# A change to a kernel

A Trainium2 kernel in raw Bass. Each change is traced through the code before it is run; then its result is given, and at the end why.

## The inputs

From the reference program:

~~~python
kernel_name = 'mk_adaln_ffn_d2_seqx_r4_9e93fd'
~~~

The reference program's inputs, by name, type and shape:

~~~text
x: float32 [32, 64, 1024]
cond_128: float32 [32, 128]
fside_S_0: float32 [64]
L0_cond_W0: float32 [128, 128]
L0_cond_b0: float32 [128]
L0_cond_W1: float32 [128, 128]
L0_cond_b1: float32 [128]
L0_cond_W2: float32 [128, 8]
L0_cond_b2: float32 [8]
L0_cond_weight: float32 [8, 64, 64, 1]
L0_cond_bias_k: float32 [8, 64]
L0_ffn_gate: float32 [8, 16]
L0_ffn_kernel: float32 [1024, 1024]
L0_ffn_bias: float32 [1024]
L0_ffn_lora_A: float32 [16, 32, 1024]
L0_ffn_lora_B: float32 [16, 1024, 32]
L0_ffn_lora_A_shared: float32 [32, 1024]
L0_ffn_lora_B_shared: float32 [1024, 32]
L1_cond_weight: float32 [64, 16, 9]
L1_cond_c_weight: float32 [64, 128]
L1_ffn_w12: float32 [2048, 1024]
L1_ffn_b12: float32 [2048]
L1_ffn_w3: float32 [1024, 1024]
L1_ffn_b3: float32 [1024]
~~~

## The kernel

This version passes the check below. Parts that the changes do not touch are left out, as marked.

~~~python
import numpy as np
import concourse.bass as bass
from concourse import mybir
from contextlib import ExitStack
F32 = mybir.dt.float32
F32R = mybir.dt.float32r
ALU = mybir.AluOpType
ACT = mybir.ActivationFunctionType
AX = mybir.AxisListType
P = 128
NB, NC, NL = 32, 64, 1024
ROWS = NB * NC
TILES = ROWS // P
KT = NL // P
HALF = 512
NE, ND = 8, 128
NG, ROWS_G = 8, ROWS // 8
TG = ROWS_G // P
NLORA, RANK = 16, 32
OC = 4
NPART = NC // OC
OCT, R8 = 4, 8
PH, BLK = 8, NL // 8
CG, GRP, TAPS = 16, 4, 9
# ... lines 25 to 27 left out
def layered_kernel(nc, x, cond, fside, c0_w0, c0_b0, c0_w1, c0_b1, c0_w2, c0_b2, c0_weight, c0_bias_k,
# ... lines 29 to 42 left out
    with ctx:
        BASE = -(-nc.sbuf_base // 64) * 64
        def at(name, shape, kb, dt=F32):
            return nc.alloc_sbuf_tensor_at(name, shape, dt, offset=BASE + int(kb * 1024))
        def sem(name):
            return ctx.enter_context(nc.semaphore(name))
        wk_hi = at("wk_hi", [P, KT, NL], 0, F32R)
        wk_lo = at("wk_lo", [P, KT, NL], 32, F32R)
        NA = (NG + 1) * RANK
        la_hi = at("la_hi", [P, KT, NA], 64, F32R)
        la_lo = at("la_lo", [P, KT, NA], 73, F32R)
# ... lines 54 to 64 left out
        y_f = [at(f"y_f{s}", [P, HALF], 152.25 + 2 * s) for s in range(2)]
        z_1 = [at(f"z_1{s}", [P, ROWS_G], 156.25 + s, F32R) for s in range(2)]
        lb_1 = [at(f"lb_1{s}", [P, NL], 158.25 + 4 * s, F32R) for s in range(2)]
        lb_2 = [at(f"lb_2{s}", [P, NL], 182.25 + 4 * s, F32R) for s in range(2)]
        y_bias = at("y_bias", [P, ROWS], 166.25)
        mix = at("mix", [P, TILES, P], 174.25)
        c_bias = at("c_bias", [P, ROWS], 182.25)
        taps = at("taps", [P, GRP, 2, P], 190.25)
        f_bias = at("f_bias", [P, NL], 194.25)
        ident = at("ident", [P, P], 198.25)
# ... lines 75 to 85 stand in the diff
        w9_raw = at("w9_raw", [NC, CG, TAPS], 137.5)
        cw_raw = at("cw_raw", [NC, ND], 138.25)
        lbs_t = at("lbs_t", [RANK, NL], 158.25)
        lbs_c = [at("lbs_hi", [RANK, NL], 170.25), at("lbs_lo", [RANK, NL], 158.25)]
        sel = at("sel", [NLORA, P], 190.25)
        yb_r, ones = at("yb_r", [P, HALF // 2], 155.25), at("ones", [P, P], 157.25)
        las_raw = at("las_raw", [RANK, NL], 186.25)
        small = iter(range(int(182.25 * 32), int(186.25 * 32)))
        def tiny(name, shape):
            k = next(small)
            for _ in range(-(-4 * int(np.prod(shape[1:])) // 32) - 1):
                next(small)
            return at(name, shape, k / 32)
        w0_s, w1_s = at("w0_s", [P, P], 138.75), at("w1_s", [P, P], 139.25)
        emb_s, emb_t = tiny("emb_s", [NB, ND]), tiny("emb_t", [ND, NB])
        cw_t, biask_s = tiny("cw_t", [ND, NC]), tiny("biask_s", [P, NC])
        fside_s = tiny("fside_s", [NB, NC])
        yb_c, cb_c = tiny("yb_c", [NB, NC]), tiny("cb_c", [NB, NC])
        h1_s, h2_s = tiny("h1_s", [P, NB]), tiny("h2_s", [P, NB])
        gate_c, warm = tiny("gate_c", [P, NG]), tiny("warm", [P, 1])
# ... lines 106 to 111 stand in the diff
        cf = [at(f"cf{n}", [P, 8, 256], k) for n, k in enumerate(SLOT_KB)]
        cr = [at(f"cr{n}", [P, 8, 256], k, F32R) for n, k in enumerate(SLOT_KB)]
        x8 = [at(f"x8_{s}", [P, 2 * GRP, BLK + 1], 128 + 4.03125 * s) for s in range(6)]
        c_st = [at(f"c_st{s}", [P, 256], 194.25 + s) for s in range(4)]
        Af = [at(f"w_a_f{s}", [P, 2, PH, P], k) for s, k in enumerate((128, 152.25))]
        Alo = [at(f"w_a_lo{s}", [P, 2, PH, P], k, F32R) for s, k in enumerate((128, 152.25))]
        Sf = [at(f"w_s_f{s}", [P, 4, 4, P], k) for s, k in enumerate((136, 160.25))]
        Slo = [at(f"w_s_lo{s}", [P, 4, 4, P], k, F32R) for s, k in enumerate((136, 160.25))]
        Shi = [at(f"w_s_hi{s}", [P, 4, 4, P], k, F32R) for s, k in enumerate((144, 168.25))]
        Ahi = [at(f"w_a_hi{s}", [P, 12, P], k, F32R) for s, k in enumerate((182.25, 176.25))]
        raw2 = at("w_a_raw", [P, 2, PH, P], 24)
        raw_first = [at(f"raw_first{s}", [P, NL], 64 + 4 * s) for s in range(2)]
        s1 = [at(f"s1_{s}", [P, HALF], (190.25, 188.25)[s]) for s in range(2)]
        s2 = [at(f"s2_{s}", [P, HALF], (192.25, 194.25)[s]) for s in range(2)]
# ... lines 126 to 128 left out
        QH = KT // 2
# ... lines 130 to 149 left out
        ps = ctx.enter_context(nc.psum_tensor("ps", [P, 8 * HALF], F32))
        def bank(n, k=1):
            return ps[:, n * HALF:(n + k) * HALF]
        cond_in = sem("cond_in")
        mlp_in = sem("mlp_in")
        biask_in = sem("biask_in")
        small_in = sem("small_in")
        gate_in, la_in, las_in = sem("gate_in"), sem("la_in"), sem("las_in")
        expert_in, fbias_in, b12_in = sem("expert_in"), sem("fbias_in"), sem("b12_in")
# ... lines 159 to 164 left out
        consts_made = sem("consts_made")
        mix_zeroed, wpad_zeroed = sem("mix_zeroed"), sem("wpad_zeroed")
        setup_chain = sem("setup_chain")
        cond_t, emb_taken = sem("cond_t"), sem("emb_taken")
        gate_mm, gate_taken = sem("gate_mm"), sem("gate_taken")
# ... lines 170 to 179 stand in the diff
        wpad_made, taps_mm, taps_made = sem("wpad_made"), sem("taps_mm"), sem("taps_made")
        las_mm, las_hi_made, las_lo_made = sem("las_mm"), sem("las_hi_made"), sem("las_lo_made")
        gate_made = sem("gate_made")
        lbs_turned, lbs_made = sem("lbs_turned"), sem("lbs_made")
        lb_hi_made = sem("lb_hi_made")
        lora_mm = sem("lora_mm")
        lora_taken = sem("lora_taken")
        la_hi_made = sem("la_hi_made")
# ... lines 188 to 194 stand in the diff
        y_taken = sem("y_taken")
        y_hi_made, y_lo_made = sem("y_hi_made"), sem("y_lo_made")
        z_mm, z_hi_made, z_taken = sem("z_mm"), sem("z_hi_made"), sem("z_taken")
# ... lines 198 to 226 left out
        res_loaded = [sem(f"res_loaded{s}") for s in range(2)]
        o_mm = sem("o_mm")
        out_made = sem("out_made")
# ... lines 230 to 236 stand in the diff
        def raw_of(k):
            return k if k < RAW_LBS else k + 1
        def wait_slot(eng, n):
            if n in POOL_WK:
# ... lines 241 to 247 stand in the diff
        LO_A, HI_A = dict(zip(PRODUCTS, (12, 13, 4, 6, 8, 10, 0))), dict(zip(PRODUCTS, (1, 3, 5, 7, 9, 11, 2)))
        LO_B, HI_B = dict(zip(PRODUCTS, (14, 1, 5, 16, 4, 12, 8))), dict(zip(PRODUCTS, (13, 9, 6, 7, 15, 10, 11)))
        W_BLOCK = list(range(NJ)) + [7, 6, 0, 1, 2, 3, 4, 5]
        def unit_set(u):
            return 1 - u % 2 if u < HALF_UNITS else u % 2
        def prep_set(n):
# ... lines 254 to 268 stand in the diff
            eng.wait_ge(lb_shared, 64)
            eng.wait_ge(lora_taken, 4 + pair + 3)
            for odd in range(2):
                k = R8 * (2 * pair + odd)
                for hl, dst in ((0, lb_1[0][k:k + R8, :]), (0, lb_1[0][RANK + k:RANK + k + R8, :]),
                                (0, lb_2[0][k:k + R8, :]), (1, lb_2[0][RANK + k:RANK + k + R8, :])):
                    eng.dma_start(dst.bitcast(F32), lb_c[hl][pair][64 * odd:64 * odd + R8, :]).then_inc(lb_loaded[0], 16)
        block = ctx.enter_context(nc.Block())
        @block.sync
        def _(sp):
            def load_raw(n, src, rows=P):
                if n >= 4:
                    wait_slot(sp, n - 4)
                sp.dma_start(raw[n % 4][0:rows, :], src).then_inc(raw_in[n % 4], 16)
# ... lines 283 to 321 stand in the diff
            load_wk(7)
            sp.wait_ge(lbs_made, 2)
            for dst, hl in ((lb_1[0][64:96, :], 0), (lb_1[0][96:128, :], 0)):
                sp.dma_start(dst.bitcast(F32), lbs_c[hl][:, :]).then_inc(lb_shared, 16)
            for hl in range(2):
                sp.dma_start(lb_dram[NG, hl], lbs_c[hl][:, :]).then_inc(lbs_stored, 16)
            sp.wait_ge(cb_stored, 16)
            for dst, hl in ((lb_2[0][64:96, :], 0), (lb_2[0][96:128, :], 1)):
                sp.dma_start(dst.bitcast(F32), lbs_c[hl][:, :]).then_inc(lb_shared, 16)
            wait_slot(sp, raw_of(KT - 2))
            load_x(3, 3)
            sp.wait_ge(taps_mm, 1)
            load_x(2, 2)
# ... lines 335 to 337 left out
            sp.dma_start(y_bias[:, QUART:], bias_dram[0, QUART:].partition_broadcast(P)).then_inc(bias_rest_loaded, 16)
            first_group_lb(sp, 0)
            wait_slot(sp, raw_of(7))
            sp.dma_start(b3_s[:, :], b3.partition_broadcast(P)).then_inc(b3_in, 16)
            sp.wait_ge(lora_taken, N_LORA)
            for pair in range(2):
                for hl in range(2):
                    for odd in range(2):
                        sp.dma_start(lb_w[hl, odd, pair], lb_c[hl][pair][64 * odd:64 * odd + 64, :]).then_inc(lb_stored[pair], 16)
# ... lines 347 to 356 left out
            def load_lb(s, src, top):
                for n in range(2):
                    sp.dma_start(lb_1[s][top + n * RANK:top + (n + 1) * RANK, :].bitcast(F32),
                                 src[0:RANK, :]).then_inc(lb_loaded[s], 16)
                sp.dma_start(lb_2[s][top:top + 2 * RANK, :].bitcast(F32), src).then_inc(lb_loaded[s], 16)
# ... lines 362 to 562 left out
        def _(pool):
            pool.memset(ident[:, :], 0.0).then_inc(consts_made, 1)
            pool.wait_ge(consts_made, 1)
            pool.affine_select(out=ident[:, :], in_=ident[:, :], compare_op=ALU.not_equal, fill=1.0,
                               base=0, pattern=[[-1, P]], channel_multiplier=1).then_inc(consts_made, 1)
            pool.memset(sel[:, :], 0.0).then_inc(consts_made, 1)
            pool.wait_ge(consts_made, 3)
            sel_v = sel[:, :].rearrange("n (a r) -> n a r", r=R8)
# ... lines 571 to 578 stand in the diff
            pool.memset(mix[:, :, :], 0.0).then_inc(mix_zeroed, 1)
            def gather_la(g, s):
                for src, c0 in ((la_hi, 0), (la_lo, RANK)):
                    ins = pool.tensor_copy(la_g[s][:, :, c0:c0 + RANK], src[:, :, ds(g * RANK, RANK)].bitcast(F32))
                ins.then_inc(la_gathered, 1)
            for k in POOL_WK:
                pool.wait_ge(wk_hi_made, k + 1)
                pool.tensor_tensor(wk_lo[:, k, :], raw[k % 4][:, :], wk_hi[:, k, :], ALU.subtract).then_inc(wk_lo_pool, 1)
            pool.wait_ge(lbs_made, 1)
            pool.tensor_tensor(lbs_c[1][:, :].bitcast(F32R), lbs_t[:, :], lbs_c[0][:, :], ALU.subtract).then_inc(lbs_made, 1)
            pool.wait_ge(la_hi_made, 4)
            pool.wait_ge(lora_taken, 4)
            pool.wait_ge(lb_turned, 2)
            pool.wait_ge(las_hi_made, 1)
            pool.wait_ge(las_lo_made, 1)
# ... lines 594 to 603 left out
            pool.wait_ge(wk_lo_made, KT - len(POOL_WK))
# ... lines 605 to 621 left out
            for t in range(TILES - 4, TILES - 2):
# ... lines 623 to 627 left out
        def _(act):
            act.sem_inc(c_taken, 8)
            act.dma_start(w0_s[:, :], c0_w0).then_inc(cond_in, 16)
            with nc.allow_non_contiguous_dma(reason="a few columns of small arrays"):
# ... lines 632 to 640 stand in the diff
                               bank(LA_BANKS[n]).rearrange("p (a c) -> p a c", a=2), ACT.Copy).then_inc(la_hi_made, 1)
            act.wait_ge(cond_in, 48)
            act.wait_ge(h1_mm, 1)
# ... lines 644 to 649 left out
            def wk_hi_part(k):
                n = raw_of(k)
                act.wait_ge(raw_in[n % 4], 16 * (n // 4 + 1))
                act.activation(wk_hi[:, k, :], raw[n % 4][:, :], ACT.Copy).then_inc(wk_hi_made, 1)
            def split_y(t, s, a):
                act.wait_ge(u_mm, t + 1)
                for h in range(2):
                    act.wait_ge(y_taken, t * 2 + h + 1)
                    act.activation(y_hi[s][:, a, 4 * h:4 * h + 4, :].rearrange("p k r -> p (k r)"),
                                   y_f[h][:, :], ACT.Copy).then_inc(y_hi_made, 1)
# ... lines 660 to 686 stand in the diff
            wk_hi_part(4)
            la_hi_part(3)
            wk_hi_part(5)
            with nc.allow_non_contiguous_dma(reason="a few columns of small arrays"):
                act.dma_start(f_bias[:, :], f0_bias.partition_broadcast(P)).then_inc(fbias_in, 16)
            wk_hi_part(6)
            wk_hi_part(7)
# ... lines 694 to 710 left out
            def c_hi_part(f, hi):
                act.activation(cr[hi][:, :, :].rearrange("p b e -> p (b e)"), cf[f][:, :, :].rearrange("p b e -> p (b e)"),
                               ACT.Copy).then_inc(c_hi_made, 1)
            def a_hi(n, half):
                s = prep_set(n)
                if n < HALF_UNITS:
                    act.wait_ge(turned, 2 * n + half + 1)
                    src = Af[s]
                else:
                    act.wait_ge(a_in, 16 * (n - HALF_UNITS + 1))
                    src = raw2
                src, dst = (src[:, 0], Ahi[s][:, 0:8]) if half == 0 else (src[:, 1, 4:], Ahi[s][:, 8:])
                act.activation(dst, src, ACT.Copy).then_inc(w_hi_made, 1)
            def s_hi(n, part):
                s, two = prep_set(n), slice(2 * part, 2 * part + 2)
                act.wait_ge(ws_made, 4 * n + 3 + part)
                act.activation(Shi[s][:, two], Sf[s][:, two], ACT.Copy).then_inc(w_hi_made, 1)
# ... lines 728 to 734 left out
            act.wait_ge(r_stored[0], 16 * TILES // 2)
# ... lines 736 to 738 left out
            def part_copy(u, n):
# ... lines 740 to 748 left out
                act.activation((s1[u % 2], s2[u % 2], s3)[n][:, :], bank((x, x, y)[n]), ACT.Copy).then_inc(part_copied, 1)
# ... lines 750 to 783 left out
            act.wait_ge(c_taken, 8 + NB)
# ... lines 785 to 813 left out
            def w3_hi_part(n, done):
                act.wait_ge(w3_in[n], 16)
                act.wait_ge(g_mm, 7 * (GATE_UNITS - 1) + done)
                act.activation(W3_OPS[n][1][:, :, :], W3_OPS[n][0][:, :, :], ACT.Copy).then_inc(w3_hi_made, 1)
            def h_hi_part(u, s, loaded):
                act.wait_ge(h_loaded[s], loaded)
                act.activation(h_hi0[s][:, :, :], h_f[s][:, :, 0, :], ACT.Copy).then_inc(h_hi_made, 1)
                act.activation(h_hi1[s][:, :, :], h_f[s][:, QH:, 1, :], ACT.Copy).then_inc(h_hi_made, 1)
            def hs_hi_part(u, s):
                act.wait_ge(hs_made, u * 4 + 4)
                for n in range(2):
                    act.activation(hs_hi[s][:, 2 * n:2 * n + 2, :, :], hs_f[s][:, 2 * n:2 * n + 2, :, :], ACT.Copy).then_inc(h_hi_made, 1)
# ... lines 826 to 849 left out
        def _(dve):
            steps = [0]
            def link(ins):
                steps[0] += 1
                ins.then_inc(setup_chain, 1)
                dve.wait_ge(setup_chain, steps[0])
            dve.sem_inc(x1_made, 2)
            dve.sem_inc(h_made, 4)
            dve.wait_ge(consts_made, 2)
            for n, m in enumerate(m_r):
                src, w = (m_r[n - 1] if n else ident), m.shape[1]
# ... lines 861 to 871 stand in the diff
                                  la_hi[:, 2 * n:2 * n + 2, 0:NG * RANK], ALU.subtract).then_inc(lora_taken, 1)
            def wk_lo_part(k):
                dve.wait_ge(wk_hi_made, k + 1)
                dve.tensor_tensor(wk_lo[:, k, :], raw[raw_of(k) % 4][:, :], wk_hi[:, k, :], ALU.subtract).then_inc(wk_lo_made, 1)
                dve.wait_ge(wk_lo_made, k + 1 - len(POOL_WK))
                dve.sem_inc(raw_free, 1)
# ... lines 878 to 910 stand in the diff
                    if not first:
                        dve.wait_ge(y_lo_made, t * 2 + h - 1)
                    dve.tensor_tensor(y_f[h][:, :].rearrange("p (k r) -> p k r", r=P),
                                      bank(h).rearrange("p (k r) -> p k r", r=P),
                                      y_bias[:, ds(t * P, P)].unsqueeze(1).to_broadcast([P, 4, P]), ALU.add).then_inc(y_taken, 1)
            def y_rest(t, s, a):
                for h in range(2):
                    dve.wait_ge(y_hi_made, t * 2 + h + 1)
                    dve.tensor_tensor(y_lo[s][:, a, 4 * h:4 * h + 4, :].rearrange("p k r -> p (k r)"),
                                      y_f[h][:, :], y_hi[s][:, a, 4 * h:4 * h + 4, :].rearrange("p k r -> p (k r)"),
                                      ALU.subtract).then_inc(y_lo_made, 1)
            def take_y(t, s, a):
                add_bias(t)
                y_rest(t, s, a)
            def take_z(g, s, first=False):
# ... lines 926 to 931 left out
                for top in (0, 2 * RANK):
                    a, b = slice(top, top + RANK), slice(top + RANK, top + 2 * RANK)
                    dve.tensor_tensor(z_2[s][a, :], z[a, :], z_1[s][a, :], ALU.subtract)
                    last = dve.tensor_copy(z_2[s][b, :], z_1[s][a, :])
                last.then_inc(z_taken, 1)
            def take_x1(t, s):
                dve.wait_ge(u_mm, t + 5)
                dve.wait_ge(xb_made, t + 1)
# ... lines 940 to 970 stand in the diff
            dve.wait_ge(lbs_turned, 1)
            dve.sem_inc(raw_free, 1)
            la_lo_part(2)
            turn_lora_b(2)
            turn_lora_b(3)
            la_lo_part(3)
            dve.wait_ge(lora_mm, 4)
            wk_lo_part(4)
            turn_lora_b(0)
            turn_lora_b(1)
            wk_lo_part(5)
# ... lines 982 to 1028 left out
            def turn_w12(n, half):
                dve.wait_ge(w_in[half], 64 * (n + 1))
                dst = Af[prep_set(n)][:, half]
                dve.transpose(dst.rearrange("p q (m b) -> p q m b", m=4),
                              (raw if n else raw_first)[half][:, :].rearrange("p (m a q) -> p q m a", m=4, q=PH)).then_inc(turned, 1)
                dve.wait_ge(turned, 2 * n + half + 1)
                dve.sem_inc(w_free, 1)
            def weight_sums(n):
# ... lines 1037 to 1041 left out
                dve.tensor_tensor(s[:, 2], a11, a21, ALU.subtract).then_inc(ws_made, 1)
                dve.wait_ge(ws_made, 4 * n + 1)
                dve.tensor_tensor(s[:, 1], s[:, 0], a11, ALU.subtract).then_inc(ws_made, 1)
                dve.wait_ge(ws_made, 4 * n + 3)
                dve.tensor_tensor(s[:, 3], a12, s[:, 1], ALU.subtract).then_inc(ws_made, 1)
            def s_lo(n, part):
# ... lines 1048 to 1050 left out
                dve.tensor_tensor(Slo[s][:, two], Sf[s][:, two], Shi[s][:, two], ALU.subtract).then_inc(w_lo_made, 1)
            def a_lo(n, half):
# ... lines 1053 to 1056 left out
                src = Af[s] if n < HALF_UNITS else raw2
                if half == 0:
                    ins = dve.tensor_tensor(Alo[s][:, 0], src[:, 0], Ahi[s][:, 0:8], ALU.subtract)
                else:
                    ins = dve.tensor_tensor(Alo[s][:, 1, 4:], src[:, 1, 4:], Ahi[s][:, 8:], ALU.subtract)
# ... lines 1062 to 1072 left out
            def take_half(b, half, dst):
                src = bank(b % 8).rearrange("p (g q o) -> p q g o", g=GRP, q=PH)[:, 4 * half:4 * half + 4]
# ... lines 1075 to 1255 left out
            def h_lo_sums(u, s, n):
                dve.wait_ge(h_hi_made, u * 4 + 3 + n)
                part = slice(2 * n, 2 * n + 2)
                dve.tensor_tensor(hs_lo[s][:, part, :, :], hs_f[s][:, part, :, :], hs_hi[s][:, part, :, :],
                                  ALU.subtract).then_inc(h_lo_made, 1)
# ... lines 1261 to 1328 left out
        def _(pe):
            pe.sem_inc(u_mm, 4)
            def mm(o, l, r, start, stop):
                return pe.matmul(o, l, r, start=start, stop=stop)
            def products(o, l_hi, l_lo, r_hi, r_lo, first, last):
                for n, (l, r) in enumerate(((l_hi, r_hi), (l_hi, r_lo), (l_lo, r_hi))):
                    for dst, src in zip(o, r):
                        ins = mm(dst, l, src, first and n == 0, last and n == 2)
                return ins
            def la_result(n):
                dst = bank(LA_BANKS[n])
                for a in range(2):
                    cols = dst[:, a * ROWS_G:(a + 1) * ROWS_G].rearrange("p (g k r) -> p k g r", k=OCT, r=R8)
                    for k in range(OCT):
                        c0 = (2 * n + a) * P
                        last = mm(cols[:, k], la_raw[:, k, c0:c0 + P], gate_e[:, :, :].rearrange("p g r -> p (g r)"),
                                  True, True)
                last.then_inc(lora_mm, 1)
            pe.wait_ge(consts_made, 2)
            pe.wait_ge(cond_in, 48)
# ... lines 1349 to 1391 stand in the diff
                for half in range(2):
                    for q in range(PH):
                        k0 = 8 + 8 * half - q
                        last = pe.transpose(bank(6 + half)[:, q * NC:(q + 1) * NC],
                                            wpad[:, k0:k0 + PH, :].rearrange("o k c -> o (k c)"), ident[0:NC, 0:NC])
                last.then_inc(taps_mm, 1)
            def lb_result_mm(n):
                m = LB_ORDER[n]
                pe.wait_ge(lb_turned, 2 * (n // 2) + 2)
                dst = bank(LB_BANKS[n])
                for odd in range(2):
                    src = lb_t[:, 2 * (m % 2) + odd, 2 * (m // 2):2 * (m // 2) + 2].rearrange("p c q b -> p (c q b)")
                    last = mm(dst[64 * odd:64 * odd + 64, :], gate_e[:, :, :].rearrange("p g r -> p (g r)"), src,
                              True, True)
                last.then_inc(lora_mm, 1)
            def y_tile(t, slot, loaded, first=False):
                pe.wait_ge(x_loaded[slot], loaded)
                for h in range(2):
                    if not first:
                        pe.wait_ge(y_taken, t * 2 + h - 1)
                    for k in range(4):
                        c0 = (4 * h + k) * P
                        last = mm(bank(h)[:, k * P:(k + 1) * P], x_in[slot][:, c0:c0 + P],
                                  mix[:, ds(t, 1), :].rearrange("p a r -> p (a r)"), True, True)
                    last.then_inc(y_mm, 1)
            def z_group(g, s, first=False):
# ... lines 1418 to 1422 left out
                for k in range(KT):
                    mm(dst, la_g[s][:, k, :], y_hi[s][:, :, k, :], k == 0, False)
                    last = mm(dst, la_g[s][:, k, :], y_lo[s][:, :, k, :], False, k == KT - 1)
                last.then_inc(z_mm, 1)
# ... lines 1427 to 1440 left out
            def u_lora(dst, t, s, a, g):
                pe.wait_ge(z_taken, g + 1)
                rows = slice(a * P, (a + 1) * P)
                for z, b in ((z_1, lb_1), (z_2, lb_2)):
                    for half in range(2):
                        last = mm(dst[half], z[s][:, rows], b[s][:, half * HALF:(half + 1) * HALF], False, b is lb_2)
                last.then_inc(u_mm, 1)
            def first_u(a, k):
                pe.wait_ge(y_lo_made, 2 * a + 1 + k // 4)
                if k in POOL_WK:
                    pe.wait_ge(wk_lo_pool, k + 1)
# ... lines 1452 to 1482 stand in the diff
            for k in range(4, 8):
                dst, dst1 = first_u(0, k), first_u(1, k)
            pe.wait_ge(lora_taken, 4 + 3)
            z_group(0, 0, True)
            y_tile(2, 2, 16)
            y_tile(3, 3, 16)
            pe.wait_ge(lb_loaded[0], LB_FIRST[0])
            u_lora(dst, 0, 0, 0, 0)
            u_lora(dst1, 1, 0, 1, 0)
            pe.wait_ge(lora_taken, N_LORA)
# ... lines 1493 to 1516 left out
            def convolve(b):
                t = b // 2
                if b in (2, 4):
                    pe.wait_ge(x1_made, TILES + t)
# ... lines 1521 to 1523 left out
                for g in range(GRP):
                    src, dst = x8[t % 6][:, (b % 2) * GRP + g, :], bank(b % 8)[:, g * P:(g + 1) * P]
                    mm(dst, src[:, 0:BLK], taps[:, g, 0, :], True, False)
                    last = mm(dst, src[:, 1:BLK + 1], taps[:, g, 1, :], False, True)
                last.then_inc(conv_mm, 1)
            pe.wait_ge(y_taken, 2 * TILES)
            for b in range(NB):
                convolve(b)
            def gate_product(o, left, slots, name, first):
                lo, hi = slots[0][name], slots[1][name]
                for q in range(4):
                    (l_hi, l_lo), cols = left(q), slice(q * NC, (q + 1) * NC)
                    r_hi, r_lo = cr[hi][:, :, cols], cr[lo][:, :, cols]
                    for n, (l, r) in enumerate(((l_hi, r_hi), (l_hi, r_lo), (l_lo, r_hi))):
                        last = pe.matmul(o, l, r, start=first and q == 0 and n == 0, stop=q == 3 and n == 2,
                                         skip_group_check=True)
                last.then_inc(g_mm, 1)
            def gate_unit(u, s, par, slots, n=None, c_first=None):
# ... lines 1542 to 1569 left out
                if c_first == 0:
                    pe.wait_ge(c_taken, 8 + NB)
# ... lines 1572 to 1586 left out
            def out_product(o, left, right, first):
                for k in range(QH):
                    (l_hi, l_lo), (r_hi, r_lo) = left(k), (right[1][:, k, :], right[2][:, k, :])
                    for n, (l, r) in enumerate(((l_hi, r_hi), (l_hi, r_lo), (l_lo, r_hi))):
                        last = pe.matmul(o, l, r, start=first and k == 0 and n == 0, stop=k == QH - 1 and n == 2,
# ... lines 1592 to 1648 left out
~~~

## The check

Each version is built for the chip and then run in the instruction-level simulator with its race detector on. The run must end, and the outputs must be finite and agree with the reference within bounds. A version can fail by a data race, a semaphore race, a deadlock, NaN or inf, wrong values, a read of memory that it has not written, or a refusal by the build. The simulator fills memory that was never written with NaN and refuses most reads of bytes that still belong to an earlier tile.

## Change 1, to the kernel above

~~~diff
--- before.py
+++ after.py
@@ -75,11 +75,10 @@
         b12_s = at("b12_s", [P, 2, NJ], 198.75)
         gate_e = at("gate_e", [P, NG, R8], 199)
         raw = [at(f"raw{s}", [P, NL], k) for s, k in enumerate((199.75, 203.75, 90, 140))]
-        expert = at("expert", [P, OC * NC], 152.25)
-        att_s = at("att_s", [P, 4, 4, NB], 153.25)
+        expert = at("expert", [P, 4, NC], 152.25)
+        att_s = at("att_s", [P, 2, TILES, NPART], 153.25)
         la_raw = at("la_raw", [P, OCT, NL], 48)
         lb_t = at("lb_t", [P, OCT, 4, PH, 32], 112)
-        mix_t = at("mix_t", [P, 4 * OC, 2, NC], 144.25)
         lb_c = [[at(f"lb_c_{n}{pair}", [P, NL], k) for pair, k in enumerate(ks)]
                 for n, ks in (("hi", (162.25, 186.25)), ("lo", (90, 203.75)))]
         wpad = at("wpad", [NC, 24, CG], 136)
@@ -106,6 +105,7 @@
         m_r = [tiny(f"m{n}", [P, n]) for n in (64, 32, 16, 8)]
         w2_s, gate_t = tiny("w2_s", [P, NE]), tiny("gate_t", [NLORA, NG])
         b0_s, b1_s, b2_s = tiny("b0_s", [P, 1]), tiny("b1_s", [P, 1]), tiny("b2_s", [NB, NE])
+        att0 = tiny("att0", [P, NB])
         lg, ex, att = tiny("lg", [NB, NE]), tiny("ex", [NB, NE]), tiny("att", [NB, NE, NPART])
         nmax, esum, rsum = tiny("nmax", [NB, 1]), tiny("esum", [NB, 1]), tiny("rsum", [NB, 1])
         SLOT_KB = [8 * n for n in range(16)] + [199.75]
@@ -170,10 +170,10 @@
         h1_mm, h1_act, h2_mm, h2_act = sem("h1_mm"), sem("h1_act"), sem("h2_mm"), sem("h2_act")
         lg_mm, nmax_made, exp_made = sem("lg_mm"), sem("nmax_made"), sem("exp_made")
         att_made, att_mm, att_taken = sem("att_made"), sem("att_mm"), sem("att_taken")
-        part_mm, part_taken = sem("part_mm"), sem("part_taken")
-        mix_mm, mix_made = sem("mix_mm"), sem("mix_made")
+        part_mm = sem("part_mm")
+        mix_made, taps_in = sem("mix_made"), sem("taps_in")
         bias_mm, bias_made = sem("bias_mm"), sem("bias_made")
-        yb_spread, yb_mm, yb_made = sem("yb_spread"), sem("yb_mm"), sem("yb_made")
+        yb_spread, yb_made = sem("yb_spread"), sem("yb_made")
         yb_stored, cb_stored = sem("yb_stored"), sem("cb_stored")
         bias_rest_loaded = sem("bias_rest_loaded")
         c_bias_loaded = [sem(f"c_bias_loaded{s}") for s in range(2)]
@@ -188,7 +188,7 @@
         lb_shared = sem("lb_shared")
         lbs_stored, lb_stored = sem("lbs_stored"), [sem(f"lb_stored{n}") for n in range(2)]
         wk_hi_made, wk_lo_made, wk_lo_pool = sem("wk_hi_made"), sem("wk_lo_made"), sem("wk_lo_pool")
-        lb_in = [sem(f"lb_in{c}") for c in range(4)]
+        lb_in = [sem(f"lb_in{c}") for c in range(2)]
         lb_turned = sem("lb_turned")
         la_gathered = sem("la_gathered")
         y_mm = sem("y_mm")
@@ -230,7 +230,7 @@
         out_stored = [sem(f"out_stored{s}") for s in range(2)]
         OUT_BANK = {"x": 0, "y": 2, "w": 4}
         N_LORA = 8
-        LA_BANKS, LB_BANKS = (4, 5, 6, 7), (0, 1, 6, 7)
+        LA_BANKS, LB_BANKS, MIX_BANKS = (4, 5, 6, 7), (0, 1, 6, 7), (4, 5, 3, 1)
         RAW_LBS, QUART = 4, HALF // 2
         LB_ORDER = (2, 3, 0, 1)
         POOL_WK = (0,)
@@ -241,7 +241,7 @@
                 eng.wait_ge(wk_lo_pool, n + 1)
             else:
                 eng.wait_ge(raw_free, n + 1 - len(POOL_WK))
-        lb_raw = [at(f"lb_raw{s}", [P, NL], 144.25 + 4 * s) for s in range(2)] + [at(f"lb_raw{s}", [P, NL], 74 + 4 * s) for s in (2, 3)]
+        lb_raw = [at(f"lb_raw{s}", [P, 2 * NL], k) for s, k in enumerate((144.25, 82))]
         LB_FIRST, LB_NEXT = (256, 96), 48
         HALF_UNITS, GATE_UNITS, PREPS = NJ, 2 * NJ, 2 * NJ - 2
         PRODUCTS = ("b11", "b21", "t2", "t1", "t3", "b22", "t4")
@@ -254,15 +254,15 @@
             return 1 - n % 2 if n < HALF_UNITS else n % 2
         def block_of(u):
             return W_BLOCK[u]
-        def mix_result(a):
-            v = ps[a * NC:(a + 1) * NC, 4 * HALF:].rearrange("p (o c t a) -> p a t c o", o=4 * OC, c=4, a=2)
-            return v[:, a]
+        def mix_part(a, q):
+            return mix[a * NC:(a + 1) * NC, :, a * NC:(a + 1) * NC].rearrange("p t (o q) -> p q t o", q=4)[:, q]
+        def mix_result(a, q):
+            return bank(MIX_BANKS[q])[a * NC:(a + 1) * NC, 0:TILES * NPART].rearrange("p (t o) -> p t o", o=NPART)
         def lb_result(n):
             return bank(LB_BANKS[n]).rearrange("p (c q b) -> p c q b", c=2, q=PH)
         def lb_part(hl, n):
             m = LB_ORDER[n]
-            return (lb_c[hl][m % 2][:, :].rearrange("p (c b q) -> p c q b", c=4, q=PH)
-                    [:, 2 * (m // 2):2 * (m // 2) + 2])
+            return lb_c[hl][m % 2][:, :].rearrange("p (z b c q) -> p z c q b", z=2, c=2, q=PH)[:, m // 2]
         lb_w = lb_dram[0:NG].rearrange("g h (k o r) n -> h o k g r n", k=2, o=2)
         def first_group_lb(eng, pair):
             eng.wait_ge(lbs_stored, 32)
@@ -283,39 +283,36 @@
             sp.dma_start(emb_s[:, :], cond).then_inc(cond_in, 16)
             sp.dma_start(w1_s[:, :], c0_w1).then_inc(mlp_in, 16)
             sp.dma_start(w2_s[:, :], c0_w2).then_inc(mlp_in, 16)
-            sp.dma_start(expert[:, :], c0_weight.rearrange("k (c o) i a -> (k c) (o i a)", o=OC)).then_inc(expert_in, 16)
+            sp.dma_start(expert[:, :, :], c0_weight.rearrange("k (c q) i a -> (k c) q (i a)", q=4)).then_inc(expert_in, 16)
+            sp.dma_start(w9_raw[:, :, :], c1_weight).then_inc(taps_in, 16)
             with nc.allow_non_contiguous_dma(reason="a gate of 8 x 16"):
                 sp.dma_start(gate_t[:, :], f0_gate.rearrange("g n -> n g")).then_inc(gate_in, 16)
             def load_wk(k):
                 load_raw(raw_of(k), f0_kernel[k * P:(k + 1) * P, :])
             def load_x(t, k):
                 sp.dma_start(x_in[k][:, :], x_rows[ds(t * P, P), :]).then_inc(x_loaded[k], 16)
+            load_x(0, 0)
             load_wk(0)
-            load_x(0, 0)
+            load_x(1, 1)
             la_v = lora_a.rearrange("n (k r) i -> k n r i", k=OCT)
             for k in range(OCT):
                 sp.dma_start(la_raw[:, k, :], la_v[k]).then_inc(la_in, 16)
             load_wk(1)
-            load_x(1, 1)
             load_wk(2)
             load_wk(3)
             def store_bias(n, src, stored):
                 sp.wait_ge(bias_made, n + 1)
                 sp.dma_start(bias_dram[n].rearrange("(b o) -> b o", o=NC), src[:, :]).then_inc(stored, 16)
-            lb_v = lora_b.rearrange("(a n) (c b q) r -> c a b n (q r)", n=4, c=4, b=32)
-            def load_lora_b(c):
+            lb_v = lora_b.rearrange("(a n) (z b e) r -> z a b n (e r)", n=4, z=2, b=32)
+            def load_lora_b(z):
                 for a in range(4):
-                    sp.dma_start(lb_raw[c][32 * a:32 * a + 32, :].rearrange("b (n e) -> b n e", n=4),
-                                 lb_v[c, a]).then_inc(lb_in[c], 16)
-            sp.wait_ge(gate_mm, 1)
-            load_lora_b(2)
-            load_lora_b(3)
+                    sp.dma_start(lb_raw[z][32 * a:32 * a + 32, :].rearrange("b (n e) -> b n e", n=4),
+                                 lb_v[z, a]).then_inc(lb_in[z], 16)
+            load_lora_b(1)
             load_raw(RAW_LBS, lora_b_s.rearrange("(b o) r -> b (o r)", b=32), rows=32)
-            sp.wait_ge(mix_mm, 4)
-            load_lora_b(0)
-            load_lora_b(1)
             store_bias(0, yb_c, yb_stored)
             load_wk(4)
+            load_lora_b(0)
             load_wk(5)
             store_bias(1, cb_c, cb_stored)
             load_wk(6)
@@ -571,8 +568,7 @@
             pool.affine_select(out=sel_v, in_=sel_v, compare_op=ALU.not_equal, fill=1.0,
                                base=0, pattern=[[-1, NLORA], [0, R8]], channel_multiplier=1).then_inc(consts_made, 1)
             pool.dma_start(las_raw[:, :], lora_a_s).then_inc(las_in, 16)
-            for dst, src in ((cw_raw[:, :], c1_c_weight), (w9_raw[:, :, :], c1_weight),
-                             (fside_s[:, :], fside.partition_broadcast(NB))):
+            for dst, src in ((cw_raw[:, :], c1_c_weight), (fside_s[:, :], fside.partition_broadcast(NB))):
                 pool.dma_start(dst, src).then_inc(small_in, 16)
             pool.memset(ones[:, :], 1.0).then_inc(consts_made, 1)
             pool.memset(wpad[:, :, :], 0.0).then_inc(wpad_zeroed, 1)
@@ -632,9 +628,9 @@
                 act.dma_start(b0_s[:, :], c0_b0.rearrange("(p a) -> p a", a=1)).then_inc(cond_in, 16)
                 act.dma_start(b1_s[:, :], c0_b1.rearrange("(p a) -> p a", a=1)).then_inc(mlp_in, 16)
                 act.dma_start(b2_s[:, :], c0_b2.partition_broadcast(NB)).then_inc(mlp_in, 16)
-            act.dma_start(biask_s[:, :], c0_bias_k.unsqueeze(1).to_broadcast([NE, NPART, NC])).then_inc(biask_in, 16)
             act.wait_ge(consts_made, 2)
             act.activation(warm[:, :], ident[:, 0:1], ACT.Gelu)
+            act.dma_start(biask_s[:, :], c0_bias_k.unsqueeze(1).to_broadcast([NE, NPART, NC])).then_inc(biask_in, 16)
             def la_hi_part(n):
                 act.wait_ge(lora_mm, n + 1)
                 act.activation(la_hi[:, 2 * n:2 * n + 2, 0:NG * RANK],
@@ -660,27 +656,28 @@
             def lb_hi_part(n):
                 act.wait_ge(lora_mm, 4 + n + 1)
                 act.activation(lb_part(0, n).bitcast(F32R), lb_result(n), ACT.Copy).then_inc(lb_hi_made, 1)
+            act.wait_ge(las_mm, 1)
+            act.activation(la_hi[:, :, NG * RANK:], bank(2)[:, P:P + KT * RANK].rearrange("p (k r) -> p k r", r=RANK),
+                           ACT.Copy).then_inc(las_hi_made, 1)
             wk_hi_part(0)
             act.wait_ge(mix_zeroed, 1)
-            act.wait_ge(mix_mm, 4)
-            act.activation(mix[NC:, :, NC:].rearrange("p t (c o) -> p t c o", c=4), mix_result(1), ACT.Copy).then_inc(mix_made, 1)
-            act.wait_ge(yb_mm, 1)
-            act.activation(y_bias[:, 0:QUART], bank(3)[:, 0:QUART], ACT.Copy).then_inc(yb_made, 1)
-            wk_hi_part(1)
+            for q in range(4):
+                act.wait_ge(part_mm, q + 1)
+                act.activation(mix_part(1, q), mix_result(1, q), ACT.Copy).then_inc(mix_made, 1)
+            act.wait_ge(bias_mm, 1)
+            act.activation(y_bias[:, 0:QUART], bank(0)[:, QUART:2 * QUART], ACT.Copy).then_inc(yb_made, 1)
             split_y(0, 0, 0)
-            act.wait_ge(las_mm, 1)
-            act.activation(la_hi[:, :, NG * RANK:], bank(3)[:, 0:KT * RANK].rearrange("p (k r) -> p k r", r=RANK),
-                           ACT.Copy).then_inc(las_hi_made, 1)
-            wk_hi_part(2)
-            la_hi_part(0)
             act.wait_ge(taps_mm, 1)
             for half in range(2):
                 last = act.activation(taps[:, :, half, :].rearrange("p g (q o) -> p g q o", q=PH),
                                       bank(6 + half).rearrange("p (q g o) -> p g q o", q=PH, g=GRP), ACT.Copy)
             last.then_inc(taps_made, 1)
             split_y(1, 0, 1)
+            wk_hi_part(1)
+            la_hi_part(0)
+            wk_hi_part(2)
+            la_hi_part(1)
             wk_hi_part(3)
-            la_hi_part(1)
             act.wait_ge(lbs_turned, 1)
             act.activation(lbs_c[0][:, :].bitcast(F32R), lbs_t[:, :], ACT.Copy).then_inc(lbs_made, 1)
             la_hi_part(2)
@@ -861,11 +858,6 @@
                 link(dve.tensor_tensor(m[:, :], src[:, 0:w], src[:, w:2 * w], ALU.add))
             dve.wait_ge(cond_t, 1)
             dve.tensor_copy(emb_t[:, :], bank(0)[:, 0:NB]).then_inc(emb_taken, 1)
-            dve.wait_ge(gate_mm, 1)
-            dve.tensor_copy(gate_c[:, :], bank(1)[:, 0:NG]).then_inc(gate_taken, 1)
-            dve.wait_ge(gate_taken, 1)
-            dve.tensor_tensor(gate_e[:, :, :], gate_c[:, :].unsqueeze(2).to_broadcast([P, NG, R8]),
-                              m_r[-1][:, :].unsqueeze(1).to_broadcast([P, NG, R8]), ALU.mult).then_inc(gate_made, 1)
             def la_lo_part(n):
                 dve.wait_ge(la_hi_made, n + 1)
                 dve.tensor_tensor(la_lo[:, 2 * n:2 * n + 2, 0:NG * RANK], bank(LA_BANKS[n]).rearrange("p (a c) -> p a c", a=2),
@@ -878,33 +870,41 @@
             dve.wait_ge(lg_mm, 1)
             link(dve.tensor_tensor(lg[:, :], bank(0)[0:NB, 128:136], b2_s[:, :], ALU.add))
             dve.reduce_max(nmax[:, :], lg[:, :], AX.X, negate=True).then_inc(nmax_made, 1)
+            dve.wait_ge(wpad_zeroed, 1)
+            dve.wait_ge(taps_in, 16)
+            dve.tensor_copy(wpad[:, 8:8 + TAPS, :], w9_raw[:, :, :].rearrange("o c k -> o k c")).then_inc(wpad_made, 1)
             dve.wait_ge(exp_made, 1)
             link(dve.reciprocal(rsum[:, :], esum[:, :]))
             dve.tensor_scalar(att[:, :, :], ex[:, :].unsqueeze(2).to_broadcast([NB, NE, NPART]), rsum[:, :], None,
                               ALU.mult).then_inc(att_made, 1)
+            dve.wait_ge(gate_mm, 1)
+            dve.tensor_copy(gate_c[:, :], bank(1)[:, 0:NG]).then_inc(gate_taken, 1)
             dve.wait_ge(att_mm, 1)
-            dve.tensor_tensor(att_s[:, :, :, :], bank(0)[:, 160:160 + NB].unsqueeze(1).unsqueeze(1).to_broadcast([P, 4, 4, NB]),
-                              m_r[2][:, :].rearrange("p (c q) -> p q c", c=4).unsqueeze(3).to_broadcast([P, 4, 4, NB]),
+            dve.tensor_tensor(att_s[:, :, :, :],
+                              bank(0)[:, 160:160 + NB].rearrange("p (t a) -> p a t", a=2).unsqueeze(3).to_broadcast([P, 2, TILES, NPART]),
+                              m_r[2][:, :].unsqueeze(1).unsqueeze(1).to_broadcast([P, 2, TILES, NPART]),
                               ALU.mult).then_inc(att_taken, 1)
+            dve.tensor_scalar(att0[:, :], bank(0)[:, 160:160 + NB], m_r[2][:, 0:1], None, ALU.mult).then_inc(att_taken, 1)
             dve.wait_ge(biask_in, 16)
             dve.scalar_tensor_tensor(out=yb_r[:, :].rearrange("p (b o) -> p b o", o=NC),
                                      in0=bank(0)[:, 160:160 + QUART // NC].unsqueeze(2).to_broadcast([P, QUART // NC, NC]),
                                      scalar=m_r[2][:, 0:1],
                                      in1=biask_s[:, :].unsqueeze(1).to_broadcast([P, QUART // NC, NC]),
                                      op0=ALU.mult, op1=ALU.mult).then_inc(yb_spread, 1)
-            dve.wait_ge(wpad_zeroed, 1)
-            dve.wait_ge(small_in, 48)
-            dve.tensor_copy(wpad[:, 8:8 + TAPS, :], w9_raw[:, :, :].rearrange("o c k -> o k c")).then_inc(wpad_made, 1)
+            dve.wait_ge(gate_taken, 1)
+            dve.tensor_tensor(gate_e[:, :, :], gate_c[:, :].unsqueeze(2).to_broadcast([P, NG, R8]),
+                              m_r[-1][:, :].unsqueeze(1).to_broadcast([P, NG, R8]), ALU.mult).then_inc(gate_made, 1)
+            dve.wait_ge(las_mm, 1)
+            link(dve.tensor_copy(cw_t[:, :], bank(2)[:, 0:NC]))
+            dve.wait_ge(las_hi_made, 1)
+            dve.tensor_tensor(la_lo[:, :, NG * RANK:], bank(2)[:, P:P + KT * RANK].rearrange("p (k r) -> p k r", r=RANK),
+                              la_hi[:, :, NG * RANK:], ALU.subtract).then_inc(las_lo_made, 1)
+            dve.wait_ge(mix_zeroed, 1)
             for q in range(4):
                 dve.wait_ge(part_mm, q + 1)
-                dve.tensor_copy(mix_t[:, OC * q:OC * (q + 1), :, :],
-                                bank(4 + q)[:, 0:OC * NC].rearrange("p (o i) -> p o i", o=OC).unsqueeze(2)
-                                .to_broadcast([P, OC, 2, NC])).then_inc(part_taken, 1)
-            dve.wait_ge(mix_zeroed, 1)
-            dve.wait_ge(mix_mm, 4)
-            dve.tensor_copy(mix[0:NC, :, 0:NC].rearrange("p t (c o) -> p t c o", c=4), mix_result(0)).then_inc(mix_made, 1)
+                dve.tensor_copy(mix_part(0, q), mix_result(0, q)).then_inc(mix_made, 1)
             dve.wait_ge(bias_mm, 1)
-            dve.tensor_copy(yb_c[:, :], bank(0)[0:NB, 256:256 + NC]).then_inc(bias_made, 1)
+            dve.tensor_copy(yb_c[:, :], bank(0)[0:NB, 3 * NC:4 * NC]).then_inc(bias_made, 1)
             def add_bias(t, first=False):
                 for h in range(2):
                     dve.wait_ge(y_mm, t * 2 + h + 1)
@@ -940,31 +940,26 @@
                 dve.tensor_tensor(blocks(x1_t[s]), bank(2 + 2 * s, 2).rearrange("p (b h q) -> p h q b", h=2, q=4),
                                   blocks(x1_t[s]), ALU.add).then_inc(x1_made, 1)
             def turn_lora_b(c):
-                dve.wait_ge(lb_in[c], 64)
-                src = lb_raw[c][:, :].rearrange("p (n q k r) -> p k q n r", n=4, q=PH, k=OCT)
+                dve.wait_ge(lb_in[c // 2], 64)
+                src = lb_raw[c // 2][:, :].rearrange("p (n c q k r) -> p c k q n r", n=4, c=2, q=PH, k=OCT)
                 for k in range(OCT):
-                    last = dve.transpose(lb_t[:, k, c], src[:, k])
+                    last = dve.transpose(lb_t[:, k, c], src[:, c % 2, k])
                 last.then_inc(lb_turned, 1)
             def lb_lo_part(n):
                 dve.wait_ge(lb_hi_made, n + 1)
                 dve.tensor_tensor(lb_part(1, n).bitcast(F32R), lb_result(n), lb_part(0, n), ALU.subtract).then_inc(lora_taken, 1)
             dve.wait_ge(yb_made, 1)
             add_bias(0, True)
-            dve.wait_ge(las_mm, 1)
-            link(dve.tensor_copy(cw_t[:, :], bank(2)[:, 0:NC]))
             y_rest(0, 0, 0)
-            wk_lo_part(1)
-            dve.wait_ge(las_hi_made, 1)
-            dve.tensor_tensor(la_lo[:, :, NG * RANK:], bank(3)[:, 0:KT * RANK].rearrange("p (k r) -> p k r", r=RANK),
-                              la_hi[:, :, NG * RANK:], ALU.subtract).then_inc(las_lo_made, 1)
-            la_lo_part(0)
+            add_bias(1)
             dve.wait_ge(bias_mm, 2)
             dve.tensor_tensor(cb_c[:, :], bank(2)[0:NB, NC:2 * NC], fside_s[:, :], ALU.add).then_inc(bias_made, 1)
-            add_bias(1)
+            y_rest(1, 0, 1)
+            wk_lo_part(1)
+            la_lo_part(0)
             wk_lo_part(2)
-            y_rest(1, 0, 1)
+            la_lo_part(1)
             wk_lo_part(3)
-            la_lo_part(1)
             dve.wait_ge(raw_in[RAW_LBS % 4], 16 * (RAW_LBS // 4 + 1))
             dve.transpose(lbs_t[:, :].rearrange("p (b o q) -> p o q b", b=32, q=PH),
                           raw[RAW_LBS % 4][0:32, :].rearrange("p (o q r) -> p o q r", r=RANK, q=PH)).then_inc(lbs_turned, 1)
@@ -1349,43 +1344,22 @@
             pe.transpose(bank(0)[:, 0:NB], emb_s[:, :], ident[0:NB, 0:NB]).then_inc(cond_t, 1)
             pe.wait_ge(emb_taken, 1)
             mm(bank(0)[:, 64:96], w0_s[:, :], emb_t[:, :], True, True).then_inc(h1_mm, 1)
-            pe.wait_ge(consts_made, 4)
-            pe.wait_ge(gate_in, 16)
-            mm(bank(1)[:, 0:NG], sel[:, :], gate_t[:, :], True, True).then_inc(gate_mm, 1)
             pe.wait_ge(mlp_in, 64)
             pe.wait_ge(h1_act, 1)
             mm(bank(0)[:, 96:128], w1_s[:, :], h1_s[:, :], True, True).then_inc(h2_mm, 1)
             pe.wait_ge(h2_act, 1)
             mm(bank(0)[0:NB, 128:136], h2_s[:, :], w2_s[:, :], True, True).then_inc(lg_mm, 1)
-            pe.wait_ge(att_made, 1)
-            pe.transpose(bank(0)[:, 160:160 + NB], att[:, :, :].rearrange("b e c -> b (e c)"), ident[0:NB, 0:NB]).then_inc(att_mm, 1)
-            pe.wait_ge(att_taken, 1)
-            pe.wait_ge(expert_in, 16)
-            for q in range(4):
-                mm(bank(4 + q)[:, 0:OC * NC], att_s[:, q, :, :].rearrange("p c b -> p (c b)"), expert[:, :],
-                   True, True).then_inc(part_mm, 1)
-            for q in range(4):
-                pe.wait_ge(part_taken, q + 1)
-                for o in range(OC):
-                    last = pe.transpose(bank(4 + q)[:, o * P:(o + 1) * P],
-                                        mix_t[:, OC * q + o, :, :].rearrange("p d i -> p (d i)"), ident[:, :])
-                last.then_inc(mix_mm, 1)
-            pe.wait_ge(biask_in, 16)
-            pe.wait_ge(consts_made, 5)
-            pe.wait_ge(yb_spread, 1)
-            mm(bank(3)[:, 0:QUART], ones[:, :], yb_r[:, :], True, True).then_inc(yb_mm, 1)
-            mm(bank(0)[0:NB, 256:256 + NC], att_s[:, 0, 0, :], biask_s[:, :], True, True).then_inc(bias_mm, 1)
             def small_turns():
-                pe.wait_ge(small_in, 48)
+                pe.wait_ge(small_in, 32)
                 pe.wait_ge(las_in, 16)
-                pe.wait_ge(yb_made, 1)
                 pe.transpose(bank(2)[:, 0:NC], cw_raw[:, :], ident[0:NC, 0:NC])
                 for k in range(KT):
-                    last = pe.transpose(bank(3)[:, k * RANK:(k + 1) * RANK], las_raw[:, k * P:(k + 1) * P],
+                    last = pe.transpose(bank(2)[:, P + k * RANK:P + (k + 1) * RANK], las_raw[:, k * P:(k + 1) * P],
                                         ident[0:RANK, 0:RANK])
                 last.then_inc(las_mm, 1)
             def conv_bias():
                 pe.wait_ge(setup_chain, 7)
+                pe.wait_ge(las_lo_made, 1)
                 mm(bank(2)[0:NB, NC:2 * NC], emb_t[:, :], cw_t[:, :], True, True).then_inc(bias_mm, 1)
             def turn_taps():
                 pe.wait_ge(wpad_made, 1)
@@ -1452,31 +1426,51 @@
                 else:
                     pe.wait_ge(wk_lo_made, k + 1 - len(POOL_WK))
                 return u_step(k, 0, a)
-            pe.wait_ge(mix_made, 2)
+            pe.wait_ge(consts_made, 4)
+            pe.wait_ge(gate_in, 16)
+            mm(bank(1)[:, 0:NG], sel[:, :], gate_t[:, :], True, True).then_inc(gate_mm, 1)
+            small_turns()
+            pe.wait_ge(att_made, 1)
+            pe.transpose(bank(0)[:, 160:160 + NB], att[:, :, :].rearrange("b e c -> b (e c)"), ident[0:NB, 0:NB]).then_inc(att_mm, 1)
+            turn_taps()
+            pe.wait_ge(att_taken, 1)
+            pe.wait_ge(expert_in, 16)
+            pe.wait_ge(gate_taken, 1)
+            for q in range(4):
+                for a in range(2):
+                    last = mm(bank(MIX_BANKS[q])[a * NC:(a + 1) * NC, 0:TILES * NPART], expert[:, q, :],
+                              att_s[:, a, :, :].rearrange("p t o -> p (t o)"), True, True)
+                last.then_inc(part_mm, 1)
+            pe.wait_ge(biask_in, 16)
+            pe.wait_ge(consts_made, 5)
+            pe.wait_ge(yb_spread, 1)
+            pe.wait_ge(att_taken, 2)
+            mm(bank(0)[:, QUART:2 * QUART], ones[:, :], yb_r[:, :], True, True)
+            mm(bank(0)[0:NB, 3 * NC:4 * NC], att0[:, :], biask_s[:, :], True, True).then_inc(bias_mm, 1)
+            pe.wait_ge(mix_made, 8)
             pe.wait_ge(bias_made, 1)
+            pe.wait_ge(yb_made, 1)
             y_tile(0, 0, 16, True)
-            turn_taps()
-            small_turns()
+            y_tile(1, 1, 16)
+            conv_bias()
+            pe.wait_ge(bias_made, 2)
+            first_u(0, 0)
             pe.wait_ge(gate_made, 1)
             pe.wait_ge(la_in, 16 * OCT)
             la_result(0)
-            y_tile(1, 1, 16)
-            conv_bias()
             la_result(1)
-            pe.wait_ge(las_lo_made, 1)
-            pe.wait_ge(bias_made, 2)
-            first_u(0, 0)
             first_u(0, 1)
+            pe.wait_ge(lora_taken, 2)
+            first_u(1, 0)
+            first_u(1, 1)
             pe.wait_ge(taps_made, 1)
             la_result(2)
             first_u(0, 2)
+            first_u(1, 2)
             la_result(3)
-            pe.wait_ge(lora_taken, 2)
-            for k in range(3):
-                first_u(1, k)
+            dst, dst1 = first_u(0, 3), first_u(1, 3)
             lb_result_mm(0)
             lb_result_mm(1)
-            dst, dst1 = first_u(0, 3), first_u(1, 3)
             pe.wait_ge(lora_taken, 4)
             lb_result_mm(2)
             lb_result_mm(3)
~~~

### Trace

1. Hunks in order.
- Layout: `expert` [P,4,64], `att_s` [P,2,16,16], same sizes; `mix_t` gone; new tiny `att0`.
- Semaphores: `part_taken`, `mix_mm`, `yb_mm` gone; `taps_in` new; `lb_in` has two.
- `MIX_BANKS = (4, 5, 3, 1)`; `lb_raw` is two 8 KiB buffers at 144.25 and 82; new `mix_part`, `mix_result`, `lb_part` views.
- SP: loads reordered; waits on `gate_mm`, `mix_mm` removed.
- Pool: `small_in` ends at 32.
- ACT, DVE, PE: mix built directly from `expert`; `las` result moved to bank 2, `y_bias` result to bank 0; order changed.

2. Space for `tiny`. `small` holds 128 slots of 32 B. emb_s 16, emb_t 4, cw_t 8, biask_s 8, fside_s 8, yb_c 8, cb_c 8, h1_s 4, h2_s 4, gate_c 1, warm 1 make 70. m_r 8+4+2+1 = 15 gives 85. w2_s, gate_t, b0_s, b1_s, b2_s give 90. att0 4 gives 94. lg, ex 96, att (512 B) 112, three scalars 115. It fits.

3. `lb_raw[1]` spans 82 to 90 KiB. `la_lo` is 8×288×4 = 9216 B from 73, ending at 82; `raw[2]` starts at 90. No printed tensor overlaps, so the `gate_mm` wait is not needed by printed lines. The old `lb_raw3` lay at 86 to 90 and `lb_raw2` at 82 to 86: the same bytes. `lb_raw[0]` spans 144.25 to 152.25, where only the removed `mix_t` lived among printed names. Lines 54 to 64 are left out.

4. Counts. `small_in`: two DMAs, 32; PE waits 32. `setup_chain`: four m_r links, lg 5, reciprocal 6, cw_t 7; `conv_bias` waits 7. `att_taken`: att_s 1, att0 2. `mix_made`: 4 from ACT plus 4 from DVE, PE waits the full 8. `bias_mm`: 1 after att0 matmul, 2 in `conv_bias`. `lb_in[z]`: four DMAs, 64. `lora_taken`: la_lo parts 0, 1 give 2. `raw_free` order stays wk 1, 2, 3, lbs.

5. Bank 2. PE `small_turns` writes columns 0:64 and 128:384, then `las_mm`. ACT waits `las_mm` 1 and reads 128:384. DVE waits `las_mm` 1 and runs `link(dve.tensor_copy(cw_t[:, :], bank(2)[:, 0:NC]))`. Are these two reads of one bank by two engines ordered? In the old code ACT read bank 3 and DVE bank 2. Now both are bank 2 on all 128 partitions. The `dve.wait_ge(las_hi_made, 1)` comes after the cw_t copy. An earlier chain is needed. ACT's las copy stands after line 649 and before `wk_hi_part(0)`; lines 644 to 649 are left out, but ACT's main stream before it carries h1_act, h2_act and `exp_made` (no other printed place produces them). DVE's copy follows `exp_made`, `gate_mm`, `att_mm`, `biask_in`, `gate_taken`, `las_mm`. None of these follows ACT's las copy: `exp_made` precedes it, and PE's `att_mm` waits only `att_made`. So DVE's read is not after ACT's. Conversely, ACT's read waits on nothing that DVE does after cw_t. The two reads are unordered. The Trainium skill, "PSUM — Partial Sum Buffer", states that two engines on one bank and quadrant at once collide, reads against reads and disjoint columns included.

6. Banks 4, 5, 3, 1 for the mix. DVE reads partitions 0:64, ACT 64:128: different quadrants, both after `part_mm` q+1, which rides on the a=1 matmul. Bank 1 overwrite waits `gate_taken` 1. PE writes bank q+1 while bank q is read: distinct banks. `y_tile(0)` into banks 0, 1 waits `mix_made` 8. `la_result(0)` into bank 4 comes later on PE.

7. Bank 0. PE writes 256:512 and 192:256 after `yb_spread` 1 and `att_taken` 2, so DVE's reads of 160:192 are done. Then `bias_mm` 1 releases two readers: ACT `activation(y_bias[:, 0:QUART], bank(0)[:, QUART:2 * QUART])` on 128 partitions, and DVE `tensor_copy(yb_c, bank(0)[0:NB, 3 * NC:4 * NC])` on partitions 0:32. Both touch bank 0, quadrant 0. Is one ordered after the other? DVE waits `yb_made` only after its yb_c copy; ACT waits no `bias_made`. In the old code ACT read bank 3 here. Both engines arrive from the same `part_mm` loop and wake on the same increment, so the overlap is likely in time. This is a second unordered pair on one bank and quadrant.

8. How the old code treats such pairs: every ACT and DVE read of one bank and quadrant is serialised (`la_hi_made` before `la_lo_part`, `las_hi_made`, `lb_hi_made`), though those waits are also needed for data. The old mix reads were split by quadrant. No printed line of the passing code has an unordered same-quadrant read pair that would show the detector tolerates it.

9. `att_mm` transpose into bank 0 waits `att_made`, after DVE's lg read. Banks 6, 7: `turn_taps` waits `wpad_made`; ACT reads after `taps_mm`; `la_result(2)` waits `taps_made`. `conv_bias` writes bank 2 after cw_t (chain 7) and `las_lo_made`, which follows `las_hi_made`. `first_u(0,0)` waits `bias_made` 2. `first_u(1,0)` waits `lora_taken` 2, so banks 4, 5 are drained; `u_step` is left out.

10. Deadlock check. PE `small_turns` needs only Pool DMAs. ACT: las copy, `wk_hi_part(0)` (SP load 0, no wait), mix, yb, `split_y(0)` needs `y_taken` 1, 2 from `add_bias(0)`, after `y_tile(0)`. `y_tile(1)` needs `y_taken` 1, 2. `add_bias(1)` needs `y_lo_made` 1, 2 from `y_rest(0)`. `conv_bias` follows `y_tile(1)`; cb_c follows. SP `load_raw(4)` waits `wk_lo_pool` 1. `load_wk(4)` waits `raw_free` 1; `load_lora_b(0)` then issues before `load_wk(5)`, whose wait is `raw_free` 2. DVE `turn_lora_b(0)` comes later. `la_lo_part(0)` needs `la_result(0)`, behind `first_u(0,0)`, which needs `y_lo_made` 1 and the Pool part. No cycle shows.

11. Values. Partition is (k, c), output o = 4c+q. `att_s[p,a,t,o'] = att[p, 2t+a]·m16[p,o']`. The matmul gives [i, (t, o')] = Σk att·W[k, 4o'+q, i]; `mix_part` places it at column 4o'+q. Consistent. lora_b row is 512z+16b+8c+q; `lb_part` orders (z b c q) with z = m//2, c pairs 2z, 2z+1 map to `lb_raw[z]`. Consistent. `att0` equals the old `att_s[:,0,0,:]`, mask column 0.

12. Weighing. Counts, space, indices and progress close. Two pairs of ACT and DVE reads on one bank and quadrant have no ordering: bank 2 after `las_mm` (step 5) and bank 0 after `bias_mm` (step 7). The lack of order holds on every schedule; whether the detector reports read against read on disjoint columns is the open point. The check counts PSUM bank conflicts as races, so the forecast leans to a data race, first in bank 2, else in bank 0, with a pass as the real alternative.

Verdict before the run: it fails with a data race (chance of passing: 42 in 100).

### Result

The version failed with a data race.

~~~text
PsumBankConflict: PSUM bank conflict (core 0): DVE READ(ps) and the earlier Activation READ(ps) both use PSUM bank 2, partitions 0-31, and nothing orders them: the earlier instruction is Activation instruction #10 and engine DVE is only synchronized with Activation instructions through #9.
Prior Instruction I-1367 : ACT Activation wait:S[las_mm]>=1 out=[dt.float32r@la_hi_51_set+256:[[2304, 128], [288, 8], [1, 32]]] in=[dt.float32@ps_set+1152:[[4096, 128], [1, 256]], 0, 1, 0] func=ActivationFunctionType.Copy  update:S[las_hi_made]++1
Current Instruction I-2001 : DVE TensorCopy wait:S[las_mm]>=1 out=[dt.float32@cw_t_109_set:[[64, 128], [1, 64]]] in=[dt.float32@ps_set+1024:[[4096, 128], [1, 64]]]  update:S[setup_chain]++1
~~~

## Trying a fix

Step 5 found this fault: Activation I-1367 reads bank 2 from byte 1024+128, DVE I-2001 reads it from 1024, both released by `las_mm`, while `las_hi_made` is waited for one instruction late. Step 7 names the same slip in bank 0 after `bias_mm`; `yb_made` must order that pair.

~~~diff
--- before.py
+++ after.py
@@ -896,6 +896,6 @@
                               m_r[-1][:, :].unsqueeze(1).to_broadcast([P, NG, R8]), ALU.mult).then_inc(gate_made, 1)
             dve.wait_ge(las_mm, 1)
+            dve.wait_ge(las_hi_made, 1)
             link(dve.tensor_copy(cw_t[:, :], bank(2)[:, 0:NC]))
-            dve.wait_ge(las_hi_made, 1)
             dve.tensor_tensor(la_lo[:, :, NG * RANK:], bank(2)[:, P:P + KT * RANK].rearrange("p (k r) -> p k r", r=RANK),
                               la_hi[:, :, NG * RANK:], ALU.subtract).then_inc(las_lo_made, 1)
@@ -905,4 +905,5 @@
                 dve.tensor_copy(mix_part(0, q), mix_result(0, q)).then_inc(mix_made, 1)
             dve.wait_ge(bias_mm, 1)
+            dve.wait_ge(yb_made, 1)
             dve.tensor_copy(yb_c[:, :], bank(0)[0:NB, 3 * NC:4 * NC]).then_inc(bias_made, 1)
             def add_bias(t, first=False):
@@ -949,5 +950,4 @@
                 dve.wait_ge(lb_hi_made, n + 1)
                 dve.tensor_tensor(lb_part(1, n).bitcast(F32R), lb_result(n), lb_part(0, n), ALU.subtract).then_inc(lora_taken, 1)
-            dve.wait_ge(yb_made, 1)
             add_bias(0, True)
             y_rest(0, 0, 0)
~~~

Each DVE read now follows the ACT read of its bank: `las_hi_made` before `cw_t`, `yb_made` before `yb_c`. ACT reaches both of its copies without `setup_chain` 7 or `bias_made`, so no cycle forms, and no count changes. The moved `yb_made` wait still precedes `add_bias(0, True)`. The remaining risk is a fault hidden behind the first, above all in left-out lines about the earlier `lb_raw` loads; the printed chains close, so a pass is the likelier outcome. Chance of passing: 77 in 100.

The patched version passed the check.

The run shows that the bank 2 and bank 0 orders together are enough for this check; the patched version was not run on a chip. The patch cures the fault and gives up only the overlap of each DVE copy with ACT's read. Neither order was tested alone, so the run does not show whether the check needs the bank 0 order. In the cause, "from byte 1024+128" is false, as is byte 1024: `ps_set` offsets count float32 elements, and bank 2 starts at element 1024.

## Why change 1 failed

The rule comes from the message and from the Trainium skill, "PSUM — Partial Sum Buffer": two engines on one bank and quadrant at once collide, even two reads of disjoint columns. Before the change both readers also waited on `las_mm` alone, but ACT read bank 3 and DVE bank 2. On a chip, an overlap raises an error status and can return wrong data.

The trace in hindsight. Step 5 decided it. Step 3 is false in two statements: printed `x8[4]`, `x8[5]` and `Shi[0]` also lie in 144.25 to 152.25 KiB, so `mix_t` was not the only printed name there, and `cf[10]` and `cf[11]` (with their `cr` twins) overlap 82 to 90. This did not change the result, since the patched version keeps the same layout. The result settles the doubt left in steps 8 and 12: the detector reports a read against a read on disjoint columns, so a pass deserved less weight. Step 7's bank 0 pair was never reported, since the message names only bank 2; the patched version orders it. Step 5 placed `exp_made` before the `la_hi` copy from left-out lines; the message's "#9" agrees. Steps 3 and 9 rested on left-out layout lines and on `u_step`.

To carry over. When a change packs a second result into a PSUM bank, list every read and write of that bank and quadrant, and check that each pair on two different engines is ordered, directly or through a chain of waits. A shared wait on the producer's semaphore does not order the readers, even on disjoint columns.
